# A change to a kernel

A Trainium2 kernel in raw Bass. Each change is traced through the code before it is run; then its result is given, and at the end why.

## The inputs

From the reference program:

~~~python
kernel_name = 'mk_gnn_ffn_d2_gnn_r16_3c8294'
~~~

The reference program's inputs, by name, type and shape:

~~~text
x: float32 [3125, 256]
src: int32 [53125]
dst: int32 [53125]
edge_type_3: int32 [53125]
edge_weight: float32 [53125]
L0_gnn_Win: float32 [256, 256]
L0_gnn_b_in: float32 [256]
L0_gnn_Wq: float32 [3, 256, 256]
L0_gnn_bq: float32 [3, 256]
L0_gnn_Wk: float32 [3, 256, 256]
L0_gnn_bk: float32 [3, 256]
L0_gnn_Wv: float32 [3, 256, 256]
L0_gnn_bv: float32 [3, 256]
L0_gnn_Eemb: float32 [3, 3, 256]
L0_gnn_Wo: float32 [3, 256, 256]
L0_gnn_bo: float32 [3, 256]
L0_gnn_ln_g: float32 [3, 256]
L0_gnn_ln_b: float32 [3, 256]
L0_gnn_W1: float32 [256, 256]
L0_gnn_b1: float32 [256]
L0_gnn_W2: float32 [256, 256]
L0_gnn_b2: float32 [256]
L0_ffn_router_w: float32 [32, 256]
L0_ffn_router_b: float32 [32]
L0_ffn_W1: float32 [32, 256, 64]
L0_ffn_b1: float32 [32, 64]
L0_ffn_W2: float32 [32, 64, 256]
L0_ffn_b2: float32 [32, 256]
L1_gnn_Ws: float32 [4, 256, 64]
L1_gnn_bs: float32 [4, 64]
L1_gnn_aw: float32 [4, 129]
L1_gnn_ab: float32 [4]
L1_ffn_Wr: float32 [256, 8]
L1_ffn_br: float32 [8]
L1_ffn_W1: float32 [8, 256, 512]
L1_ffn_b1: float32 [8, 512]
L1_ffn_W2: float32 [8, 512, 256]
L1_ffn_b2: float32 [8, 256]
L1_ffn_gamma: float32 [256]
L1_ffn_beta: float32 [256]
~~~

## The kernel

This version passes the check below. Parts that the changes do not touch are left out, as marked.

~~~python
from contextlib import ExitStack, contextmanager
import numpy as np
import concourse.bass as bass
from concourse import mybir
F32, BF16, I32 = mybir.dt.float32, mybir.dt.bfloat16, mybir.dt.int32
ALU = mybir.AluOpType
ACT = mybir.ActivationFunctionType
AX = mybir.AxisListType
P = 128
N, D, E = 3125, 256, 53125
H, DH, LAYERS = 4, 64, 3
W = 16
# ... lines 13 to 15 left out
BLOCKS = NP_ // W
CT = 5
CHUNKS = NODE_TILES // CT
CN = CT * P
# ... lines 20 to 22 left out
BT = 4
TILES = -(-(E // P + BLOCKS) // BT) * BT
BATCHES = TILES // BT
TG = -(-(TILES + BT) // P)
SETS = 6
FEW = 3
TYPES = 4
MARKS = W + TYPES
MC = HW + W
FR = DH + 1
HB = 32
# ... lines 34 to 46 left out
def phase(nc, title, *names):
# ... lines 48 to 57 left out
    flat = [s for x in sems.values() for s in (x if isinstance(x, list) else [x])]
# ... lines 59 to 62 left out
def batches(eng, first, last, peel, step):
    mid = (last - first - peel) // SETS
    for b in range(first, first + peel):
        step(b, b // SETS, b % SETS)
    b0 = first + peel
    if mid:
        with eng.Fori(0, mid) as i:
            for j in range(SETS):
                step(i * SETS + (b0 + j), i + (b0 + j) // SETS, (b0 + j) % SETS)
    for b in range(b0 + mid * SETS, last):
        step(b, b // SETS, b % SETS)
def after(b, k):
    return not isinstance(b, int) or b >= k
def bc(ap, axis, count):
    a = ap.unsqueeze(axis)
    shape = list(a.shape)
    shape[axis] = count
    return a.broadcast_to(shape)
def build(nc, t, out):
# ... lines 82 to 93 left out
    with ctx:
# ... lines 95 to 115 left out
        with nc.Fori(0, LAYERS) as layer:
            qkv(nc, t, sb, pb, locals(), layer)
            with ExitStack() as st:
                sums = sb("sums", (P, BLOCKS, MC), F32, st)
# ... lines 120 to 125 left out
        with ExitStack() as st:
            sums = sb("pooled", (P, BLOCKS, FR), F32, st)
# ... lines 128 to 134 left out
def edge_sort(nc, t, sb, pb, g):
# ... lines 136 to 138 left out
    with ExitStack() as st:
# ... lines 140 to 151 left out
        before = s("before", (P, P))
# ... lines 153 to 167 left out
        with ExitStack() as ps_st, phase(
# ... lines 169 to 202 left out
            def _(v):
                v.wait_ge(m.loaded, 160)
                v.tensor_single_scalar(blk[:, :], src[:, :], 4, ALU.logical_shift_right).then_inc(m.split, 1)
                v.tensor_single_scalar(loc[:, :], src[:, :], W - 1, ALU.bitwise_and).then_inc(m.split, 1)
# ... lines 207 to 231 left out
                v.tensor_tensor(t_base[:, :], t_end[:, :], tiles[:, :], ALU.subtract).then_inc(m.split, 1)
                v.wait_ge(m.split, 9)
                v.tensor_single_scalar(s_base[:, :], t_base[:, :], float(P), ALU.mult).then_inc(m.split, 1)
# ... lines 235 to 247 left out
        with phase(nc, "tables", "step", "stored", "loaded") as (block, m):
            tb = bc(tcol[:, :], 2, BLOCKS)
            @block.vector
            def _(v):
                v.tensor_tensor(cmp[:, 0, :, :], bc(t_end[:, :], 1, TG), tb, ALU.is_le).then_inc(m.step, 1)
                v.tensor_tensor(cmp[:, 1, :, :], bc(t_base[:, :], 1, TG), tb, ALU.is_equal).then_inc(m.step, 1)
                v.wait_ge(m.step, 2)
                v.tensor_reduce(cols[:, 0:2, :], cmp[:, :, :, :], axis=AX.X, op=ALU.add).then_inc(m.step, 1)
                v.wait_ge(m.step, 3)
                v.tensor_single_scalar(cols_i[:, :], cols[:, 0, :], float(BLOCKS - 1), ALU.min).then_inc(m.step, 1)
                v.tensor_scalar(cols[:, 2, :], cols[:, 1, :], -1.0, 1.0, ALU.mult, ALU.add).then_inc(m.step, 1)
# ... lines 259 to 278 left out
        with ExitStack() as ps_st, phase(
# ... lines 280 to 291 left out
            def _(v):
                def hot(i, j):
                    v.tensor_tensor(onehot[:, j, 0:GR, :], bc(iota_b[:, :], 1, GR),
                                    bc(blk_f[:, bass.ds(i * GR, GR)], 2, BLOCKS), ALU.is_equal).then_inc(m.hot[j], 1)
# ... lines 296 to 300 left out
                v.tensor_tensor(given[32:64, 0, :], s_base[32:64, :], given[32:64, 0, :], ALU.subtract).then_inc(m.given_ready, 1)
                hot(0, 0)
                def turn(it, j):
# ... lines 304 to 307 left out
                    v.tensor_tensor(given[32:64, 1 - j, :], total[32:64, j, 0:BLOCKS], given[32:64, 1 - j, :],
                                    ALU.subtract).then_inc(m.given_ready, 1)
                    v.wait_ge(m.hot[j], it + 1)
                    for k in range(GR):
                        v.wait_ge(m.prior[k], i + 1)
                        v.tensor_tensor_reduce(out=prod[:, k, :], in0=onehot[:, j, k, :],
                                               in1=taken[:, k, 0:BLOCKS], scale=1.0, scalar=0.0, op0=ALU.mult,
                                               op1=ALU.add, accum_out=pos[:, j, k:k + 1]).then_inc(m.ranked, 1)
                    v.tensor_scalar(beyond[:, j, :], blk_f[:, bass.ds(i * GR, GR)], float(BLOCKS) - 0.5,
                                    float(1 << 24), ALU.is_ge, ALU.mult).then_inc(m.step, 1)
# ... lines 318 to 325 left out
                    if after(it, 1):
                        v.wait_ge(m.written[j], it * (16 * GR))
                    v.scalar_tensor_tensor(idx[:, j, :], pos_i[:, j, 1, :], float(TILES), pos_i[:, j, 2, :],
                                           ALU.mult, ALU.add).then_inc(m.step, 1)
# ... lines 330 to 359 left out
            def _(pool):
                with pool.Fori(0, TURNS // 2) as it:
                    for j in range(2):
                        pool.wait_ge(m.idx_ready[j], it + 1)
                        pool.sem_inc(m.turn, 1)
                        for k in range(GR):
                            pool.indirect_dma_start(
                                slot_d, bass.IndirectOffsetOnAxis(ap=idx[:, j, k:k + 1], axis=0), rec_c[:, j, k, :], None,
# ... lines 368 to 371 left out
        with phase(nc, "slots", "loaded", "own_ready") as (block, m):
# ... lines 373 to 383 left out
            def _(v):
                v.memset(g["kv"][:, :, :, :], 0.0)
                v.wait_ge(m.loaded, 16)
                own = marks[:, :, 0:W]
                v.tensor_tensor(own, bc(iota_w[:, :], 1, TILES), bc(slot_rec[:, :, 1], 2, W), ALU.is_equal).then_inc(m.own_ready, 1)
                v.tensor_tensor(marks[:, :, W:MARKS], bc(iota_w[:, 0:TYPES], 1, TILES), bc(slot_rec[:, :, 2], 2, TYPES), ALU.is_equal)
                v.wait_ge(m.own_ready, 1)
                v.tensor_single_scalar(own, own, -1.0, ALU.add)
# ... lines 392 to 404 left out
def normalize(v, c, src, dst, stats, mv, std, rstd, eps, m):
# ... lines 406 to 414 left out
    v.reciprocal(rstd[:, :], std[:, :]).then_inc(m.ln_step, 1)
    v.wait_ge(m.ln_step, c * 4 + 3)
    for u in range(CT):
        last = v.tensor_scalar(dst[:, u, :], src(u), mv[:, u, 0:1], rstd[:, u:u + 1], ALU.subtract, ALU.mult)
# ... lines 419 to 424 left out
def hidden_in(nc, t, sb, pb, g):
    x, hid, ident, eps, x_d = g["x"], g["hid"], g["ident"], g["eps"], g["x_d"]
    with ExitStack() as st:
# ... lines 428 to 433 left out
        with phase(nc, "hid", "loaded", "turn", "ln_step", "std_ready", "banks_ready", "copied", "prod_ready", "stored+dve",
# ... lines 435 to 444 left out
            def _(v):
                v.wait_ge(m.loaded, 32)
                with v.Fori(0, CHUNKS) as c:
# ... lines 448 to 452 left out
                    for b in range(3):
                        n = min(2, CT - 2 * b)
                        v.wait_ge(m.prod_ready, c * 3 + (b + 1))
                        v.tensor_tensor(hid[:, bass.ds(c * CT + 2 * b, n), :],
                                        prod[:, b, 0:n * D].rearrange("p (u d) -> p u d", u=n),
                                        bc(b_in[:, :], 1, n), ALU.add).then_inc(m.stored, 1)
# ... lines 459 to 478 left out
def qkv(nc, t, sb, pb, g, layer):
    hid, ident, kv_d, q_d = g["hid"], g["ident"], g["kv_d"], g["q_d"]
    with ExitStack() as st:
# ... lines 482 to 489 left out
        with phase(nc, "qkv", "loaded", "hb_ready", "banks_ready", "copied+act", "kv_ready", "kv_rows+dve", "q_ready", "q_rows+act",
# ... lines 491 to 525 left out
            def _(act):
# ... lines 527 to 530 left out
                with act.Fori(0, CHUNKS) as c:
                    copy_transposed(act, c, banks, hT, m.banks_ready, m.copied)
                    act.wait_ge(m.q_stored, c * 16 + FREE)
                    for h in range(H):
                        for f in range(2):
                            r = h * 2 + f
                            act.wait_ge(m.q_ready, c * (2 * H) + (r + 1))
                            for a in range(2):
                                last = act.activation(
                                    qs[a * DH:(a + 1) * DH, f * (CB // 2):(f + 1) * (CB // 2), a, h * W:(h + 1) * W],
                                    q_ps[a * DH:(a + 1) * DH, r % 2, 0:HALF].rearrange("p (b w) -> p b w", w=W),
# ... lines 542 to 570 left out
def attention_edges(nc, t, sb, pb, g):
    ident, ident_big, slots, marks, kv = g["ident"], g["ident_big"], g["slots"], g["marks"], g["kv"]
    keep, tile_blk, kv_d, q_d, totals = (g[k] for k in ("keep", "tile_blk", "kv_d", "q_d", "sums"))
    GH = H * H
    with ExitStack() as st:
# ... lines 576 to 580 left out
        sel = s("sel", (P, FEW, BT, W), BF16)
        kT = s("kT", (P, BT, 2, P))
        own = s("own", (P, 2, BT, H, H))
        top = s("top", (P, 2, BT, H))
        low = s("low", (P, 2, BT, H, H))
        ex = s("ex", (P, 2, BT, H, H))
        z = s("z", (P, 2, BT, H))
        rz = s("rz", (P, 2, BT, H))
        att = s("att", (P, 2, BT, H, H))
        wgt = s("wgt", (P, 2, BT, GH, W))
        acc = s("acc", (P, FEW, BT, MC))
        kT_ps = pb(st, "kT_ps", (P, BT, 2, P))
        sc_ps = pb(st, "sc_ps", (P, 2, BT, GH * W))
        out_ps = pb(st, "out_ps", (P, 2, 512))
        with phase(nc, "ae", "idx_ready", "turn", f"kv_loaded*{SETS}", f"q_loaded*{FEW}", "const_ready", "sel_ready", "kT_ready", "kT_copied",
                   "scores_ready", "own_ready", "top_ready", "low_ready", "exp_ready", "z_ready", "rz_ready",
                   "att_ready", "weights_ready", "sums_ready", "acc_ready", "kept") as (block, m):
            @block.gpsimd
            def _(pool):
                def step(b, n, k):
                    if after(b, SETS):
                        pool.wait_ge(m.sums_ready, b - SETS + 1)
                        pool.sem_inc(m.turn, 1)
                    pool.tensor_copy(idx[:, k, :], slots[:, bass.ds(b * BT, BT), 0]).then_inc(m.idx_ready, 1)
                    pool.wait_ge(m.idx_ready, b + 1)
                    pool.sem_inc(m.turn, 1)
                    for u in range(BT):
                        pool.indirect_dma_start(
                            kv[:, k, u, :], None, kv_d, bass.IndirectOffsetOnAxis(ap=idx[:, k, u:u + 1], axis=0),
                            bounds_check=NP_ - 1, oob_is_err=False).then_inc(m.kv_loaded[k], 16)
                batches(pool, 0, BATCHES, SETS, step)
            @block.sync
            def _(sp):
                def step(b, n, k):
                    blocks = tile_blocks(nc, mybir.EngineType.SP, tile_blk, b)
                    if after(b, FEW):
                        sp.wait_ge(m.scores_ready, (b - FEW) * 2 + 2)
                    for u in range(BT):
                        sp.dma_start(q[:, k % FEW, u, :], q_d[bass.ds(blocks[u] * P, P), :]).then_inc(m.q_loaded[k % FEW], 16)
                batches(sp, 0, BATCHES, SETS, step)
            @block.scalar
            def _(act):
                def copies(b):
                    for f in range(2):
                        act.wait_ge(m.kT_ready, b * 2 + (f + 1))
                        act.activation(kT[:, 2 * f:2 * f + 2, :, :], kT_ps[:, 2 * f:2 * f + 2, :, :],
                                       ACT.Copy).then_inc(m.kT_copied, 1)
                def select(b, k):
                    if after(b, FEW):
                        act.wait_ge(m.sums_ready, b - FEW + 1)
                        act.sem_inc(m.turn, 1)
                    act.activation(typ[:, k % FEW, :, 0:TYPES], marks[:, bass.ds(b * BT, BT), W:MARKS], ACT.Copy).then_inc(m.sel_ready, 1)
                    act.activation(sel[:, k % FEW, :, :], marks[:, bass.ds(b * BT, BT), 0:W], ACT.Copy, bias=1.0).then_inc(m.sel_ready, 1)
                def keep_sums(b, k):
                    blocks = tile_blocks(nc, mybir.EngineType.Activation, tile_blk, b)
                    for u in range(BT):
                        if u == 0:
                            act.wait_ge(m.acc_ready, b * BT + BT)
# ... lines 639 to 651 stand in the diff
                copies(0)
                select(0, 0)
                batches(act, 0, BATCHES - 1, SETS, step)
                step(BATCHES - 1, None, (BATCHES - 1) % SETS)
                for b in range(BATCHES - LATE, BATCHES):
                    keep_sums(b, b % SETS)
            @block.vector
            def _(v):
                def accumulate(b, k, u):
                    prev = acc[:, k % FEW, u - 1, :] if u else acc[:, (k - 1) % FEW, BT - 1, :]
                    v.scalar_tensor_tensor(acc[:, k % FEW, u, :], prev, keep[:, bass.ds(b * BT + u, 1)],
                                           out_ps[:, k % 2, u * MC:(u + 1) * MC], ALU.mult, ALU.add).then_inc(m.acc_ready, 1)
                def acc_waits(b, k):
                    v.wait_ge(m.sums_ready, b + 1)
# ... lines 666 to 715 stand in the diff
                        v.wait_ge(m.acc_ready, b * BT + u)
                        accumulate(b, b % SETS, u)
            @block.tensor
            def _(pe):
                def transposes(b, n, k):
                    pe.wait_ge(m.kv_loaded[k], n * (16 * BT) + 16 * BT)
                    for u in range(BT):
                        for i in range(2):
                            last = pe.transpose(kT_ps[:, u, i, :], kv[:, k, u, i * P:(i + 1) * P], ident[:, :])
                        if u % 2:
                            last.then_inc(m.kT_ready, 1)
                def scores(b, n, k):
                    pe.wait_ge(m.q_loaded[k % FEW], n * (SETS // FEW * 16 * BT) + (k // FEW + 1) * 16 * BT)
                    for u in range(BT):
                        pe.matmul(sc_ps[:, k % 2, u, :], ident_big[:, :], bc(marks[:, bass.ds(b * BT + u, 1), 0:W].rearrange("p a w -> p (a w)"), 1, GH), start=True, stop=False)
                        if u % 2 == 0:
                            pe.wait_ge(m.kT_copied, b * 2 + (u // 2 + 1))
                        for i in range(2):
                            last = pe.matmul(sc_ps[:, k % 2, u, i * P:(i + 1) * P], kT[:, u, i, :], q[:, k % FEW, u, :],
                                             start=False, stop=i == 1)
                        if u % 2:
                            last.then_inc(m.scores_ready, 1)
                def sums(b, n, k):
                    for u in range(BT):
                        if u % 2 == 0:
                            pe.wait_ge(m.weights_ready, b * 2 + (u // 2 + 1))
                        o = out_ps[:, k % 2, u * MC:(u + 1) * MC]
                        for i in range(H):
                            pe.matmul(o[i % 2 * DH:(i % 2 + 1) * DH, 0:HW], kv[:, k, u, D + i * DH:D + (i + 1) * DH],
                                      wgt[:, k % 2, u, i * H:(i + 1) * H, :].rearrange("p h w -> p (h w)"),
                                      start=i < 2, stop=i >= 2)
                        if u == 0:
                            pe.wait_ge(m.sel_ready, b * 2 + 2)
                        last = pe.matmul(o[:, HW:MC], typ[:, k % FEW, u, :], sel[:, k % FEW, u, :], start=True, stop=True)
                    last.then_inc(m.sums_ready, 1)
                def step(b, n, k):
# ... lines 752 to 764 stand in the diff
        def s(name, shape, dt=F32):
            return sb("nu_" + name, shape, dt, st)
        wo, ee, ew, bo = s("wo", (P, H, D)), s("ee", (DH, H, 3)), s("ew", (3, D)), s("bo", (3, D))
        gam, bet = s("gam", (P, D)), s("bet", (P, D))
        sums, types = s("sums", (P, H, CN)), s("types", (3, CN))
        stats, mv, std, rstd = ln_buffers(s)
        y, yn = s("y", (P, CT, D)), s("yn", (P, CT, D))
        ew_ps, prod = pb(st, "ew_ps", (P, 512)), pb(st, "nu_prod", (P, 3, 512))
        with phase(nc, "nu", "loaded", "ew_ready", "ew_done", "sums_laid", "prod_ready+pe", "added+dve", "turn", "ln_step", "std_ready",
                   "scaled", "shifted", "done+act") as (block, m):
            @block.sync
            def _(sp):
                one = bass.ds(layer, 1)
                sp.dma_start(wo[:, :, :], t["Wo"][one].rearrange("a p h n -> p (a h) n")).then_inc(m.loaded, 16)
                sp.dma_start(ee[:, :, :], t["Ee"][one].rearrange("a p h n -> p (a h) n")).then_inc(m.loaded, 16)
                sp.dma_start(bo[:, :], t["bo"][one].rearrange("a p n -> p (a n)")).then_inc(m.loaded, 16)
                sp.dma_start(gam[:, :], t["ln_g"][one].rearrange("a p n -> p (a n)")).then_inc(m.loaded, 16)
                sp.dma_start(bet[:, :], t["ln_b"][one].rearrange("a p n -> p (a n)")).then_inc(m.loaded, 16)
            @block.tensor
            def _(pe):
                pe.wait_ge(m.loaded, 80)
                for h in range(H):
                    last = pe.matmul(ew_ps[0:3, 0:D], ee[:, h, :], wo[0:DH, h, :], start=h == 0, stop=h == H - 1)
                last.then_inc(m.ew_ready, 1)
                pe.wait_ge(m.ew_done, 1)
                with pe.Fori(0, CHUNKS) as c:
                    pe.wait_ge(m.sums_laid, c * 2 + 2)
                    pe.wait_ge(m.added, c * 3 + FREE)
                    for u in range(CT):
                        o = prod[:, u // 2, (u % 2) * D:(u % 2 + 1) * D]
                        for h in range(H):
                            pe.matmul(o, sums[:, h, u * P:(u + 1) * P], wo[:, h, :],
# ... lines 797 to 802 left out
            def _(v):
                v.wait_ge(m.loaded, 80)
                v.wait_ge(m.ew_ready, 1)
                v.tensor_tensor(ew[:, :], ew_ps[0:3, 0:D], bo[:, :], ALU.add).then_inc(m.ew_done, 1)
                with v.Fori(0, CHUNKS) as c:
# ... lines 808 to 815 left out
                    v.tensor_tensor(y[:, :, :], yn[:, :, :], bc(gam[:, :], 1, CT), ALU.mult).then_inc(m.scaled, 1)
                    v.wait_ge(m.scaled, c + 1)
                    v.wait_ge(m.done, c + FREE)
                    v.tensor_tensor(yn[:, :, :], y[:, :, :], bc(bet[:, :], 1, CT), ALU.add).then_inc(m.shifted, 1)
                    v.wait_ge(m.done, c + (1 + FREE))
            @block.scalar
            def _(act):
                with act.Fori(0, CHUNKS) as c:
                    act.wait_ge(m.prod_ready, c * 3 + FREE)
                    act.sem_inc(m.turn, 1)
                    act.activation(sums[:, :, :].rearrange("r h (b w) -> r b h w", w=W),
                                   totals[:, bass.ds(c * CB, CB), 0:HW].rearrange("r b (h w) -> r b h w", w=W),
                                   ACT.Copy).then_inc(m.sums_laid, 1)
                    act.activation(types[:, :].rearrange("r (b w) -> r b w", w=W), totals[0:3, bass.ds(c * CB, CB), HW:MC],
# ... lines 830 to 832 left out
                    act.activation(hid[:, bass.ds(c * CT, CT), :], yn[:, :, :], ACT.Relu).then_inc(m.done, 1)
def adjustment(nc, t, sb, pb, g):
    x, hid, ident, x_d = g["x"], g["hid"], g["ident"], g["x_d"]
    with ExitStack() as st:
# ... lines 837 to 841 left out
        with phase(nc, "ad", "loaded", "x_loaded", "hb_ready", "turn", "banks_ready", "copied+act", "u_ready", "relu_ready+act", "prod_ready+pe",
# ... lines 843 to 865 left out
            def _(v):
                v.wait_ge(m.loaded, 64)
                v.wait_ge(m.x_loaded, 16)
                with v.Fori(0, CHUNKS) as c:
                    v.wait_ge(m.added, c + FREE)
                    for b in range(3):
                        n = min(2, CT - 2 * b)
                        v.wait_ge(m.prod_ready, c * 3 + (b + 1 + FREE))
                        v.tensor_tensor(y[:, 2 * b:2 * b + n, :], prod[:, b, 0:n * D].rearrange("p (u d) -> p u d", u=n),
                                        bc(a2[:, :], 1, n), ALU.add).then_inc(m.biased, 1)
# ... lines 876 to 900 left out
def expert_ffn(nc, t, sb, pb, g):
    x, ident, ident_b, eps = g["x"], g["ident"], g["ident_b"], g["eps"]
    with ExitStack() as st:
# ... lines 904 to 910 left out
        lg, eq, best, first = s("lg", (P, CT, EX0)), s("eq", (P, CT, EX0)), s("best", (P, CT)), s("first", (P, CT))
# ... lines 912 to 917 left out
        with phase(nc, "ex", "loaded", "turn", "ln_step", "std_ready", "banks_ready", "copied", "logits_ready", "pick",
# ... lines 919 to 925 left out
            def _(v):
# ... lines 927 to 929 left out
                with v.Fori(0, CHUNKS) as c:
# ... lines 931 to 933 left out
                    v.tensor_tensor(lg[:, :, :], lg_ps[:, 0:CT * EX0].rearrange("p (u e) -> p u e", u=CT),
                                    bc(rb[:, :], 1, CT), ALU.add).then_inc(m.pick, 1)
                    v.wait_ge(m.pick, c * 5 + 1)
                    v.tensor_reduce(best[:, :], lg[:, :, :], axis=AX.X, op=ALU.max).then_inc(m.pick, 1)
                    v.wait_ge(m.pick, c * 5 + 2)
                    v.tensor_tensor(eq[:, :, :], lg[:, :, :], bc(best[:, :], 2, EX0), ALU.is_equal).then_inc(m.pick, 1)
                    v.wait_ge(m.pick, c * 5 + 3)
                    v.tensor_tensor(lg[:, :, :], eq[:, :, :], bc(iota[:, :], 1, CT), ALU.mult).then_inc(m.pick, 1)
                    v.wait_ge(m.pick, c * 5 + 4)
                    v.tensor_reduce(first[:, :], lg[:, :, :], axis=AX.X, op=ALU.min).then_inc(m.pick, 1)
                    v.wait_ge(m.pick, c * 5 + 5)
                    v.tensor_tensor(hot[:, :, :], bc(first[:, :], 2, EX0), bc(iota[:, :], 1, CT),
# ... lines 946 to 1010 left out
def features(nc, t, sb, pb, g):
    x, ident, eps, f_d, as_d = g["x"], g["ident"], g["eps"], g["f_d"], g["as_d"]
    with ExitStack() as st:
# ... lines 1014 to 1023 left out
        with phase(nc, "fe", "loaded", "turn", "ln_step", "std_ready", "banks_ready", "copied", "prod_ready", "biased+dve", "weighted",
# ... lines 1025 to 1042 left out
            def _(v):
                v.wait_ge(m.loaded, 64)
                v.wait_ge(m.ones_ready, 1)
                with v.Fori(0, CHUNKS) as c:
# ... lines 1047 to 1058 left out
                    for a, aw in enumerate((aws, awd)):
                        for u in range(CT):
                            last = v.tensor_tensor(tmp[:, a, u * H:(u + 1) * H, :], heads[:, u, :, 0:DH],
                                                   aw[:, :].rearrange("p (h d) -> p h d", h=H), ALU.mult)
                        last.then_inc(m.weighted, 1)
                    v.wait_ge(m.weighted, c * 2 + 1)
                    v.tensor_reduce(a_src[:, 0, :], tmp[:, 0, :, :], axis=AX.X, op=ALU.add).then_inc(m.rows_ready, 1)
                    v.wait_ge(m.weighted, c * 2 + 2)
                    v.tensor_reduce(row[:, :, H * FR:FROW], tmp[:, 1, :, :].rearrange("p (u h) d -> p u h d", h=H),
                                    axis=AX.X, op=ALU.add).then_inc(m.rows_ready, 1)
                    for a in range(2):
# ... lines 1070 to 1073 left out
                        v.tensor_tensor(rest, a_src[:, a, :], parts[:, a, :], ALU.subtract).then_inc(m.rows_ready, 1)
# ... lines 1075 to 1094 left out
def pooling_edges(nc, t, sb, pb, g):
    ident_big, slots, marks = g["ident_big"], g["slots"], g["marks"]
    keep, tile_blk, f_d, as_d, totals = (g[k] for k in ("keep", "tile_blk", "f_d", "as_d", "sums"))
    feat = g["kv"][:, :, :, 0:FROW]
    with ExitStack() as st:
# ... lines 1100 to 1105 left out
        sel = s("sel", (P, FEW, BT, W), BF16)
        edge = s("edge", (P, FEW, BT, H))
        own = s("own", (P, 2, BT, H))
        part = s("part", (P, 2, BT, H))
        low = s("low", (P, 2, BT, H))
        ex = s("ex", (P, 2, BT, H))
        wgt = s("wgt", (P, 2, BT, H, HB))
        acc = s("acc", (P, FEW, BT, FR))
        sc_ps, out_ps = pb(st, "pe_sc", (P, 2, 512)), pb(st, "pe_out", (P, 2, 512))
        with phase(nc, "pe", "loaded", "const_ready", "turn", "idx_ready", f"feat_loaded*{SETS}", f"src_loaded*{FEW}", "edge_step",
                   "sel_ready", "scores_ready", "own_ready", "part_ready", "sum_ready", "low_ready", "exp_ready", "weights_ready",
                   "sums_ready", "acc_ready", "kept") as (block, m):
            @block.gpsimd
            def _(pool):
                def step(b, n, k):
                    if after(b, SETS):
                        pool.wait_ge(m.sums_ready, b - SETS + 1)
                        pool.sem_inc(m.turn, 1)
                    pool.tensor_copy(idx[:, k, :], slots[:, bass.ds(b * BT, BT), 0]).then_inc(m.idx_ready, 1)
                    pool.wait_ge(m.idx_ready, b + 1)
                    pool.sem_inc(m.turn, 1)
                    for u in range(BT):
                        pool.indirect_dma_start(
                            feat[:, k, u, :], None, f_d, bass.IndirectOffsetOnAxis(ap=idx[:, k, u:u + 1], axis=0),
                            bounds_check=NP_ - 1, oob_is_err=False).then_inc(m.feat_loaded[k], 16)
                batches(pool, 0, BATCHES, SETS, step)
            @block.sync
            def _(sp):
                sp.dma_start(awe[:, :], t["aw_e"]).then_inc(m.loaded, 16)
                sp.dma_start(ab[:, :], t["ab"]).then_inc(m.loaded, 16)
                def step(b, n, k):
                    blocks = tile_blocks(nc, mybir.EngineType.SP, tile_blk, b)
                    if after(b, FEW):
                        sp.wait_ge(m.scores_ready, b - FEW + 1)
                    for u in range(BT):
                        sp.dma_start(a_src[:, k % FEW, u, :], as_d[:, bass.ds(blocks[u] * W, W), :].rearrange("a w h -> a (w h)")).then_inc(m.src_loaded[k % FEW], 16)
                batches(sp, 0, BATCHES, SETS, step)
            @block.scalar
            def _(act):
                def select(b, k):
                    if after(b, FEW):
                        act.wait_ge(m.weights_ready, b - FEW + 1)
                        act.sem_inc(m.turn, 1)
                    act.activation(sel[:, k % FEW, :, :], marks[:, bass.ds(b * BT, BT), 0:W], ACT.Copy, bias=1.0).then_inc(m.sel_ready, 1)
                def keep_sums(b, k):
                    blocks = tile_blocks(nc, mybir.EngineType.Activation, tile_blk, b)
                    for u in range(BT):
                        if u == 0:
                            act.wait_ge(m.acc_ready, b * BT + BT)
# ... lines 1155 to 1157 left out
                LATE = 3
                def step(b, n, k):
                    if not isinstance(b, int) or b + 1 < BATCHES:
                        select(b + 1, (k + 1) % SETS)
                    act.wait_ge(m.low_ready, b + 1)
                    act.activation(ex[:, k % 2, :, :], low[:, k % 2, :, :], ACT.Exp, scale=-1.0).then_inc(m.exp_ready, 1)
                    if after(b, LATE):
                        keep_sums(b - LATE, (k - LATE) % SETS)
                select(0, 0)
                batches(act, 0, BATCHES - 1, SETS, step)
# ... lines 1168 to 1171 left out
            def _(v):
                def edges(b, k):
                    v.tensor_tensor(part[:, k % 2, :, :], bc(slots[:, bass.ds(b * BT, BT), 1], 2, H),
                                    bc(awe[:, :], 1, BT), ALU.mult).then_inc(m.edge_step, 1)
                    v.wait_ge(m.edge_step, b * 2 + 1)
                    v.tensor_tensor(edge[:, k % FEW, :, :], part[:, k % 2, :, :], bc(ab[:, :], 1, BT), ALU.add).then_inc(m.edge_step, 1)
                def accumulate(b, k, u):
                    prev = acc[:, k % FEW, u - 1, :] if u else acc[:, (k - 1) % FEW, BT - 1, :]
                    v.scalar_tensor_tensor(acc[:, k % FEW, u, :], prev, keep[:, bass.ds(b * BT + u, 1)],
                                           out_ps[:, k % 2, u * FR:(u + 1) * FR], ALU.mult, ALU.add).then_inc(m.acc_ready, 1)
                def acc_waits(b, k):
                    v.wait_ge(m.sums_ready, b + 1)
                    if after(b, FEW):
                        v.wait_ge(m.kept, (b - FEW) * BT + BT)
                def step(b, n, k):
                    j = k % 2
                    v.wait_ge(m.scores_ready, b + 1)
                    v.tensor_reduce(own[:, j, :, :].rearrange("p u h -> p (u h)"),
                                    sc_ps[:, j, 0:BT * HW].rearrange("p (x w) -> p x w", w=W),
                                    axis=AX.X, op=ALU.max).then_inc(m.own_ready, 1)
                    if not isinstance(b, int) or b + 1 < BATCHES:
                        edges(b + 1, (k + 1) % SETS)
                    v.wait_ge(m.own_ready, b + 1)
                    v.wait_ge(m.feat_loaded[k], n * (16 * BT) + 16 * BT)
                    v.tensor_tensor(part[:, j, :, :], own[:, j, :, :], feat[:, k, :, H * FR:FROW], ALU.add).then_inc(m.part_ready, 1)
                    old = after(b, 2)
                    if old:
                        bo, ko = b - 2, (k - 2) % SETS
                        acc_waits(bo, ko)
                        v.wait_ge(m.acc_ready, bo * BT)
                        accumulate(bo, ko, 0)
                    v.wait_ge(m.part_ready, b + 1)
                    v.wait_ge(m.edge_step, b * 2 + 2)
                    v.tensor_tensor(own[:, j, :, :], part[:, j, :, :], edge[:, k % FEW, :, :], ALU.add).then_inc(m.sum_ready, 1)
                    if old:
                        v.wait_ge(m.acc_ready, bo * BT + 1)
                        accumulate(bo, ko, 1)
                    v.wait_ge(m.sum_ready, b + 1)
                    v.tensor_scalar(low[:, j, :, :], own[:, j, :, :], 1.0 / 20.0, 0.0, ALU.mult, ALU.max).then_inc(m.low_ready, 1)
                    for u in (2, 3):
                        if old:
                            v.wait_ge(m.acc_ready, bo * BT + u)
                            accumulate(bo, ko, u)
                    v.wait_ge(m.exp_ready, b + 1)
                    v.wait_ge(m.sel_ready, b + 1)
                    v.tensor_tensor(wgt[:, j, :, :, 0:W], bc(ex[:, j, :, :], 3, W), bc(sel[:, k % FEW, :, :], 2, H),
                                    ALU.mult).then_inc(m.weights_ready, 1)
                v.memset(acc[:, :, :, :], 0.0).then_inc(m.const_ready, 1)
                v.memset(wgt[:, :, :, :, :], 0.0).then_inc(m.const_ready, 1)
# ... lines 1221 to 1226 left out
                for b in (BATCHES - 2, BATCHES - 1):
                    acc_waits(b, b % SETS)
                    for u in range(BT):
                        v.wait_ge(m.acc_ready, b * BT + u)
                        accumulate(b, b % SETS, u)
            @block.tensor
            def _(pe):
                def scores(b, n, k):
# ... lines 1235 to 1240 left out
                    last.then_inc(m.scores_ready, 1)
                def sums(b, n, k):
                    pe.wait_ge(m.weights_ready, b + 1)
                    pe.wait_ge(m.feat_loaded[k], n * (16 * BT) + 16 * BT)
                    for u in range(BT):
                        for h in range(H):
                            last = pe.matmul(out_ps[h * HB:(h + 1) * HB, k % 2, u * FR:(u + 1) * FR], wgt[:, k % 2, u, h, :],
                                             feat[:, k, u, h * FR:(h + 1) * FR], start=True, stop=True)
                    last.then_inc(m.sums_ready, 1)
                def step(b, n, k):
                    scores(b, n, k)
                    if after(b, 1):
                        sums(b - 1, n if k else n - 1, (k - 1) % SETS)
# ... lines 1254 to 1256 left out
def pooled_nodes(nc, t, sb, pb, g):
    x, hid, eps, totals, p_d, valid, node_sum = (g[k] for k in ("x", "hid", "eps", "sums", "p_d", "valid", "node_sum"))
    with ExitStack() as st:
        def s(name, shape, dt=F32):
            return sb("pn_" + name, shape, dt, st)
        sums = s("sums", (P, 2, CT, H, FR))
# ... lines 1263 to 1266 left out
        with phase(nc, "pn", "laid", "sums_loaded*2", "turn", "padding_ready", "step", "added+dve", "ln_step",
                   "std_ready", "kept+act", "cols_ready+pe", "cols_added+dve") as (block, m):
            @block.sync
            def _(sp):
                with nc.allow_non_contiguous_dma("rows of a head"):
                    for head in range(H):
                        sp.dma_start(p_d.rearrange("b w h c -> w h b c")[:, head, :, :],
                                     totals[head * HB:head * HB + W, :, :]).then_inc(m.laid, 16)
# ... lines 1275 to 1288 left out
            def _(v):
                v.memset(node_sum[:, :], 0.0).then_inc(m.padding_ready, 1)
                v.tensor_scalar(padding[:, :], valid[:, :], -1.0, 1.0, ALU.mult, ALU.add).then_inc(m.padding_ready, 1)
                v.wait_ge(m.padding_ready, 2)
                def step(c, b):
                    v.wait_ge(m.sums_loaded[b], c // 2 * 16 + 16)
                    v.tensor_tensor(total[:, :, :], sums[:, b, :, :, DH], bc(padding[:, bass.ds(c * CT, CT)], 2, H),
                                    ALU.add).then_inc(m.step, 1)
                    v.wait_ge(m.step, c * 3 + 1)
                    v.reciprocal(inv[:, :, :], total[:, :, :]).then_inc(m.step, 1)
                    v.wait_ge(m.step, c * 3 + 2)
                    for u in range(CT):
                        last = v.tensor_tensor(y[:, u, :].rearrange("p (h d) -> p h d", h=H), sums[:, b, u, :, 0:DH],
                                               bc(inv[:, u, :], 2, DH), ALU.mult)
                    last.then_inc(m.step, 1)
                    v.wait_ge(m.step, c * 3 + 3)
                    xc = x[:, bass.ds(c * CT, CT), :]
                    v.tensor_tensor(xc, xc, y[:, :, :], ALU.add).then_inc(m.added, 1)
                    v.wait_ge(m.added, c + (1 + FREE))
                    v.wait_ge(m.kept, c + FREE)
                    v.wait_ge(m.cols_ready, c + FREE)
                    v.sem_inc(m.turn, 1)
                    normalize(v, c, lambda u: x[:, bass.ds(c * CT + u, 1), :].rearrange("p a d -> p (a d)"),
                              xn, stats, mv, std, rstd, eps, m)
                    v.wait_ge(m.cols_ready, c + (1 + FREE))
                    v.tensor_tensor(node_sum[:, :], node_sum[:, :], col_ps[:, 0:2], ALU.add).then_inc(m.cols_added, 1)
                    v.wait_ge(m.cols_added, c + (1 + FREE))
# ... lines 1316 to 1327 left out
def routed_ffn(nc, t, sb, pb, g, out):
    x, hid, ident, eps, node_sum = (g[k] for k in ("x", "hid", "ident", "eps", "node_sum"))
    with ExitStack() as st:
# ... lines 1331 to 1340 left out
        with ExitStack() as ps_st, phase(nc, "ro", "loaded", "ones_ready", "logits_ready", "step", "exp_ready", "picked", "weights_ready",
# ... lines 1342 to 1358 left out
            def _(pe):
# ... lines 1360 to 1364 left out
                pe.wait_ge(m.weights_ready, 2)
                pe.matmul(ws_ps[:, 0:2], ones[0:1, :], wts[0:1, :], start=True, stop=True).then_inc(m.spread_ready, 1)
            @block.scalar
            def _(act):
                for n, (src, dst, neg, tot) in enumerate(((0, 1, 0, 1), (4, 5, 2, 3))):
                    act.wait_ge(m.step, 2 if n == 0 else 9)
                    act.activation(r[0:1, dst, :], r[0:1, src, :], ACT.Exp, bias=c1[0:1, neg:neg + 1],
                                   accum_out=c1[0:1, tot:tot + 1]).then_inc(m.exp_ready, 1)
                act.wait_ge(m.step, 21)
                act.activation(c1[0:1, 10:11], c1[0:1, 9:10], ACT.Exp).then_inc(m.exp_ready, 1)
# ... lines 1375 to 1379 left out
            def _(v):
                done = [0]
                def then(ins):
                    done[0] += 1
                    ins.then_inc(m.step, 1)
                    v.wait_ge(m.step, done[0])
# ... lines 1386 to 1394 left out
                v.wait_ge(m.exp_ready, 1)
# ... lines 1396 to 1403 left out
                v.wait_ge(m.exp_ready, 2)
# ... lines 1405 to 1416 left out
                v.wait_ge(m.exp_ready, 3)
                then(v.tensor_single_scalar(one(11), one(10), 1.0, ALU.add))
                then(v.reciprocal(one(12), one(11)))
                v.tensor_copy(wts[0:1, 0:1], one(12)).then_inc(m.weights_ready, 1)
                v.tensor_tensor(wts[0:1, 1:2], one(12), one(10), ALU.mult).then_inc(m.weights_ready, 1)
# ... lines 1422 to 1433 left out
        with phase(nc, "rf", "loaded", "hb_ready", "turn", "banks_ready", "copied+act", "h_ready", "gelu_ready+act", "prod_ready+pe",
# ... lines 1435 to 1483 left out
            def _(v):
                v.wait_ge(m.loaded, 32)
                with v.Fori(0, CHUNKS) as c:
                    for b in range(3):
                        n = min(2, CT - 2 * b)
                        v.wait_ge(m.prod_ready, c * 3 + (b + 1 + FREE))
                        v.tensor_tensor(y[:, 2 * b:2 * b + n, :], prod[:, b, 0:n * D].rearrange("p (u d) -> p u d", u=n),
                                        bc(bias[:, 0, :], 1, n), ALU.add).then_inc(m.biased, 1)
# ... lines 1492 to 1497 left out
                    v.tensor_tensor(z[:, :, :], y[:, :, :], bc(gam[:, :], 1, CT), ALU.mult).then_inc(m.scaled, 1)
                    v.wait_ge(m.scaled, c + 1)
                    v.tensor_tensor(y[:, :, :], z[:, :, :], bc(bet[:, :], 1, CT), ALU.add).then_inc(m.shifted, 1)
# ... lines 1501 to 1566 left out
~~~

## The check

Each version is built for the chip and then run in the instruction-level simulator with its race detector on. The run must end, and the outputs must be finite and agree with the reference within bounds. A version can fail by a data race, a semaphore race, a deadlock, NaN or inf, wrong values, a read of memory that it has not written, or a refusal by the build. The simulator fills memory that was never written with NaN and refuses most reads of bytes that still belong to an earlier tile.

## Change 1, to the kernel above

~~~diff
--- before.py
+++ after.py
@@ -639,13 +639,14 @@
                         act.wait_ge(m.kept, b * BT + u)
                         act.sem_inc(m.turn, 1)
                         act.activation(totals[:, bass.ds(blocks[u], 1), :], acc[:, k % FEW, u:u + 1, :], ACT.Copy).then_inc(m.kept, 1)
-                LATE = 3
+                LATE = 4
                 def step(b, n, k):
                     if not isinstance(b, int) or b + 1 < BATCHES:
                         copies(b + 1)
-                        select(b + 1, (k + 1) % SETS)
                     act.wait_ge(m.low_ready, b + 1)
                     act.activation(ex[:, k % 2, :, :, :], low[:, k % 2, :, :, :], ACT.Exp).then_inc(m.exp_ready, 1)
+                    if not isinstance(b, int) or b + 1 < BATCHES:
+                        select(b + 1, (k + 1) % SETS)
                     if after(b, LATE):
                         keep_sums(b - LATE, (k - LATE) % SETS)
                 act.wait_ge(m.const_ready, 1)
@@ -666,50 +667,56 @@
                     if after(b, FEW):
                         v.wait_ge(m.kept, (b - FEW) * BT + BT)
                 def step(b, n, k):
-                    j = k % 2
-                    for f in range(2):
-                        v.wait_ge(m.scores_ready, b * 2 + (f + 1))
-                        v.tensor_reduce(own[:, j, 2 * f:2 * f + 2, :, :].rearrange("p u g h -> p (u g h)"),
-                                        sc_ps[:, j, 2 * f:2 * f + 2, :].rearrange("p u (x w) -> p (u x) w", w=W),
-                                        axis=AX.X, op=ALU.max).then_inc(m.own_ready, 1)
-                    v.wait_ge(m.own_ready, b * 2 + 2)
-                    v.tensor_reduce(top[:, j, :, :], own[:, j, :, :, :].rearrange("p u g h -> p u h g"),
-                                    axis=AX.X, op=ALU.max).then_inc(m.top_ready, 1)
-                    v.wait_ge(m.top_ready, b + 1)
-                    v.tensor_tensor(low[:, j, :, :, :], own[:, j, :, :, :], bc(top[:, j, :, :], 2, H),
-                                    ALU.subtract).then_inc(m.low_ready, 1)
-                    old = after(b, 2)
+                    new, old, done = b < BATCHES if isinstance(b, int) else True, after(b, 1), after(b, 3)
+                    j, jo, ko, bd, kd = k % 2, (k - 1) % 2, (k - 1) % SETS, b - 3, (k - 3) % SETS
+                    def running(u):
+                        if done:
+                            if u == 0:
+                                acc_waits(bd, kd)
+                            v.wait_ge(m.acc_ready, bd * BT + u)
+                            accumulate(bd, kd, u)
+                    def best(f):
+                        if new:
+                            v.wait_ge(m.scores_ready, b * 2 + (f + 1))
+                            v.tensor_reduce(own[:, j, 2 * f:2 * f + 2, :, :].rearrange("p u g h -> p (u g h)"),
+                                            sc_ps[:, j, 2 * f:2 * f + 2, :].rearrange("p u (x w) -> p (u x) w", w=W),
+                                            axis=AX.X, op=ALU.max).then_inc(m.own_ready, 1)
+                    best(0)
                     if old:
-                        bo, ko = b - 2, (k - 2) % SETS
-                        acc_waits(bo, ko)
-                        v.wait_ge(m.acc_ready, bo * BT)
-                        accumulate(bo, ko, 0)
-                    v.wait_ge(m.exp_ready, b + 1)
-                    v.tensor_reduce(z[:, j, :, :], ex[:, j, :, :, :].rearrange("p u g h -> p u h g"),
-                                    axis=AX.X, op=ALU.add).then_inc(m.z_ready, 1)
+                        v.wait_ge(m.exp_ready, b)
+                        v.tensor_reduce(z[:, jo, :, :], ex[:, jo, :, :, :].rearrange("p u g h -> p u h g"),
+                                        axis=AX.X, op=ALU.add).then_inc(m.z_ready, 1)
+                    running(0)
+                    best(1)
                     if old:
-                        v.wait_ge(m.acc_ready, bo * BT + 1)
-                        accumulate(bo, ko, 1)
-                    v.wait_ge(m.z_ready, b + 1)
-                    v.reciprocal(rz[:, j, :, :], z[:, j, :, :]).then_inc(m.rz_ready, 1)
+                        v.wait_ge(m.z_ready, b)
+                        v.reciprocal(rz[:, jo, :, :], z[:, jo, :, :]).then_inc(m.rz_ready, 1)
+                    running(1)
+                    if new:
+                        v.wait_ge(m.own_ready, b * 2 + 2)
+                        v.tensor_reduce(top[:, j, :, :], own[:, j, :, :, :].rearrange("p u g h -> p u h g"),
+                                        axis=AX.X, op=ALU.max).then_inc(m.top_ready, 1)
                     if old:
-                        v.wait_ge(m.acc_ready, bo * BT + 2)
-                        accumulate(bo, ko, 2)
-                    v.wait_ge(m.rz_ready, b + 1)
-                    v.tensor_tensor(att[:, j, :, :, :], ex[:, j, :, :, :], bc(rz[:, j, :, :], 2, H),
-                                    ALU.mult).then_inc(m.att_ready, 1)
+                        v.wait_ge(m.rz_ready, b)
+                        v.tensor_tensor(att[:, jo, :, :, :], ex[:, jo, :, :, :], bc(rz[:, jo, :, :], 2, H),
+                                        ALU.mult).then_inc(m.att_ready, 1)
+                    running(2)
+                    if new:
+                        v.wait_ge(m.top_ready, b + 1)
+                        v.tensor_tensor(low[:, j, :, :, :], own[:, j, :, :, :], bc(top[:, j, :, :], 2, H),
+                                        ALU.subtract).then_inc(m.low_ready, 1)
+                    running(3)
                     if old:
-                        v.wait_ge(m.acc_ready, bo * BT + 3)
-                        accumulate(bo, ko, 3)
-                    v.wait_ge(m.att_ready, b + 1)
-                    v.wait_ge(m.sel_ready, b * 2 + 2)
-                    for f in range(2):
-                        v.tensor_tensor(wgt[:, j, 2 * f:2 * f + 2, :, :],
-                                        bc(att[:, j, 2 * f:2 * f + 2, :, :].rearrange("p u g h -> p u (g h)"), 3, W),
-                                        bc(sel[:, k % FEW, 2 * f:2 * f + 2, :], 2, GH), ALU.mult).then_inc(m.weights_ready, 1)
+                        v.wait_ge(m.att_ready, b)
+                        v.wait_ge(m.sel_ready, b * 2)
+                        for f in range(2):
+                            v.tensor_tensor(wgt[:, jo, 2 * f:2 * f + 2, :, :],
+                                            bc(att[:, jo, 2 * f:2 * f + 2, :, :].rearrange("p u g h -> p u (g h)"), 3, W),
+                                            bc(sel[:, ko % FEW, 2 * f:2 * f + 2, :], 2, GH), ALU.mult).then_inc(m.weights_ready, 1)
                 v.memset(acc[:, FEW - 1, BT - 1, :], 0.0)
                 v.memset(typ[:, :, :, :], 0.0).then_inc(m.const_ready, 1)
                 batches(v, 0, BATCHES, SETS, step)
+                step(BATCHES, None, BATCHES % SETS)
                 for b in (BATCHES - 2, BATCHES - 1):
                     acc_waits(b, b % SETS)
                     for u in range(BT):
@@ -752,13 +759,14 @@
                     scores(b, n, k)
                     if not isinstance(b, int) or b + 1 < BATCHES:
                         transposes(b + 1, n + 1 if k == SETS - 1 else n, (k + 1) % SETS)
-                    if after(b, 1):
-                        sums(b - 1, None, (k - 1) % SETS)
+                    if after(b, 2):
+                        sums(b - 2, None, (k - 2) % SETS)
                 pe.wait_ge(m.const_ready, 1)
                 transposes(0, 0, 0)
-                batches(pe, 0, BATCHES - 1, 1, step)
+                batches(pe, 0, BATCHES - 1, 3, step)
                 step(BATCHES - 1, (BATCHES - 1) // SETS, (BATCHES - 1) % SETS)
-                sums(BATCHES - 1, None, (BATCHES - 1) % SETS)
+                for b in (BATCHES - 2, BATCHES - 1):
+                    sums(b, None, b % SETS)
 def node_update(nc, t, sb, pb, g, layer):
     hid, eps, totals = g["hid"], g["eps"], g["sums"]
     with ExitStack() as st:
~~~

### Trace

1. The diff, hunk by hunk, all in `attention_edges`.
- ScalarE: `LATE` goes from 3 to 4, and `select(b + 1)` moves after the Exp. It touches `typ`, `sel`, `totals`, `sel_ready`, `kept`.
- VectorE: step b now does max/top/low of batch b, z/rz/att/wgt of batch b-1 and `accumulate` of batch b-3. One extra `step(BATCHES, ...)` is added. The tail over `(BATCHES - 2, BATCHES - 1)` stays. It touches `acc`, `out_ps`, `sc_ps`, `wgt`, `acc_ready`.
- TensorE: `sums` lags by 2 instead of 1, peel goes from 1 to 3, and the tail runs two `sums`.

2. Constants. `NP_` is left out. `CT = 5` must divide `NODE_TILES`, and 3125 nodes need 25 tiles, which gives 3200 rows and `BLOCKS` = 200. `E // P` = 415, `TILES` = ceil(615/4)·4 = 616, `BATCHES` = 154. Below, B = 154. The cycles found depend only on offsets between batches.

3. Is every batch accumulated once? Step b accumulates b-3 for b ≥ 3. Steps 0..153 cover batches 0..150, `step(154)` covers 151, and the tail covers 152 and 153. `acc_ready` reaches 616, as `keep_sums(153)` needs. The count is complete. In `step(154)`, `new` is false and `old` finishes batch 153.

4. Do the peels keep `after` true inside the loops? ScalarE peels 6 ≥ 4, VectorE peels 6 ≥ 3, TensorE peels 3 ≥ 2. TensorE: mid = (153 - 3)//6 = 25, b0 = 3, k = (3 + j) % 6, n = i + (3 + j)//6, which agrees with b % 6 and b // 6. The indices hold.

5. Program order per engine, where V, A and T name the steps.
- V(b): best0 [`scores_ready` ≥ 2b+1], z(b-1) [`exp_ready` ≥ b], `acc_waits(b-3)` [`sums_ready` ≥ b-2, and for b-3 ≥ 3 `kept` ≥ (b-6)·4+4], acc0, best1 [`scores_ready` ≥ 2b+2], ..., low(b), acc3, wgt(b-1) [`sel_ready` ≥ 2b].
- A(b): copies(b+1) [`kT_ready` ≥ 2b+3, 2b+4], Exp(b) [`low_ready` ≥ b+1], select(b+1) [for b+1 ≥ 3, `sums_ready` ≥ b-1], keep_sums(b-4) [`acc_ready` ≥ (b-4)·4+4].
- T(b): scores(b) [`kT_copied` 2b+1, 2b+2], transposes(b+1), sums(b-2) [`weights_ready` ≥ 2b-3, 2b-2; `sel_ready` ≥ 2b-2].

6. Is there a cycle in the steady state? V(b) needs scores(b) from T(b), Exp(b-1) from A(b-1), sums(b-3) from T(b-1), keep_sums(b-6) from A(b-2), and select(b-1) from A(b-2). A(b) needs transposes(b+1) from T(b), low(b) from V(b), sums(b-2) from T(b), and batch b-4 accumulated in V(b-1). T(b) needs copies(b) at the start of A(b-1), wgt(b-2) from the end of V(b-1), and select(b-2) from A(b-3). T(b+1) needs copies(b+1) at the head of A(b), behind A(b-1), which needs only T(b-1), V(b-1) and T(b)'s transposes. The order T(b), V(b), A(b) satisfies all of them. GpSimd's load of batch b+1 waits `sums_ready` ≥ b-4, and SyncE waits on scores(b-3), both earlier.

7. The tail. V(154) needs Exp(153) from A(153), sums(151) from T(153), and `kept` ≥ 148·4+4 from keep_sums(148) in A(152). The tail `acc_waits(152)` needs sums(152), which needs wgt(152) from V(153), and keep_sums(149) in A(153). `acc_waits(153)` needs sums(153) after V(154) and keep_sums(150), the first of ScalarE's tail, which waits on batch 150 from V(153). All are met, so a deadlock is excluded.

8. `out_ps` has two slots, `k % 2`. sums(c) overwrites the slot that accumulate(c-2) reads. Before the change, sums(c) waited on wgt(c) at the end of V(c), where batch c-2 had been accumulated. Now sums(c) waits on wgt(c) at the end of V(c+1), and V(c+1) accumulates c+1-3 = c-2 before wgt. The offset is preserved, and `v.wait_ge(m.acc_ready, bd * BT + u)` with wgt issued after acc3 gives the same chain. For c = 153, wgt comes in V(154) after batch 151.

9. `sc_ps` also has two slots. scores(b) in T(b) overwrites slot b % 2, last read by best(0) and best(1) of batch b-2 in V(b-2). What orders them? Before the change, T(b-1) ran sums(b-2), waiting on wgt(b-2) in V(b-2). Now T(b-1) runs sums(b-3), waiting on wgt(b-3), which is issued at the end of V(b-2), after `v.wait_ge(m.own_ready, b * 2 + 2)`. That covers b ≥ 3. For b = 2, T(1) runs no `sums`, since `after(1, 2)` is false. The first matmul of scores(2), `pe.matmul(sc_ps[:, k % 2, u, :], ident_big..., start=True)`, follows T(1) and `q_loaded` only.

10. Following b = 2. TensorE's waits before that matmul are these, with the same kinds of wait for batches 0 and 1. T(1) waits `kT_copied` ≥ 3, 4, from copies(1) at the head of A(0), which precedes `act.wait_ge(m.low_ready, 1)`. `kv_loaded[2]` is issued by GpSimd with no wait, since 2 < `SETS`. `q_loaded[2]` is issued by SyncE with no wait, since 2 < `FEW`. None of these depends on VectorE, apart from `const_ready` at the start. `pe.wait_ge(m.kT_copied, 5)` would order it through A(1), behind Exp(0) and low(0), but it stands after the u = 0 mask matmul. So the write to `sc_ps[:, 0, 0, :]` in T(2) is unordered with best(0) of V(0), which reads `sc_ps[:, 0, 0:2, :]`. In the passing code T(1) ran sums(0), waiting on `weights_ready` ≥ 1, which closed this. The Trainium skill, PSUM — Partial Sum Buffer, states that a TensorE write and a VectorE read on the same bank and quadrant at once raise a collision and return wrong data. This is a write-after-read race on the same bytes.

11. Batch 3: T(2) runs sums(0), waiting on wgt(0) at the end of V(1), after best of batch 1, so slot 1 is covered.

12. Other buffers.
- `kT`: copies(b+1) waits on transposes(b+1), which follow scores(b) on TensorE, where matmuls complete in order.
- `sel`/`typ`, 3 slots: select(b+1) overwrites batch b-2 after `sums_ready` ≥ b-1, that is sums(b-2), which follows wgt(b-2).
- `ex`: Exp(b) overwrites b-2 after low(b), and att(b-2) ran in V(b-1).
- `low`: low(b) overwrites b-2, whose Exp V(b-1) waited on.
- `wgt`: wgt(b-1) in V(b) overwrites b-3 after `acc_waits` saw sums(b-3).
- `acc`: slot reuse waits on `kept` for batch bd-3.
- `kv`: GpSimd waits on sums(b-6).
Each is closed by the wait named.

13. No deadlock, and the steady-state slots stay ordered. One fault remains: at batch 2 the mask matmul into `sc_ps` slot 0 has no chain to the VectorE reads of batch 0. The ordering is missing on every schedule, and it is met in the first layer. The race detector is expected to report it as a data race in PSUM before any value is compared.

Verdict before the run: it fails with a data race (chance of passing: 7 in 100).

### Result

The version failed with a data race.

~~~text
PsumBankConflict: PSUM bank conflict (core 0): PE WRITE(sc_ps) and the earlier DVE READ(sc_ps) both use PSUM bank 2, partitions 0-31, and nothing orders them: the earlier instruction is DVE instruction #1870 and engine PE is only synchronized with DVE instructions through #1869.
Prior Instruction I-3359 : DVE TensorReduce wait:S[ae_scores_ready0]>=1 out=[dt.float32@ae_own_set:[[128, 128], [1, 32]]] in=[dt.float32@sc_ps_set:[[2048, 128], [16, 32], [1, 16]]] op=AluOpType.max axis=AxisListType.X  update:S[ae_own_ready0]++1
Current Instruction I-4095 :  PE Matmult wait:S[ae_q_loaded2]>=64 out=[dt.float32@sc_ps_set:[[2048, 128], [1, 256]]] in=[dt.bfloat16@marks_set+160:[[12320, 128], [0, 16], [1, 16]], dt.bfloat16@ident_big_set:[[128, 128], [1, 128]]] start_tensor_calc=True stop_tensor_calc=False tile_size=(128, 128) tile_position=(0, 0) 
~~~

## Trying a fix

Steps 9 and 10 found this fault: the PE write (I-4095, behind `S[ae_q_loaded2]>=64`) is the batch 2 mask matmul. DVE #1870 (I-3359, `S[ae_scores_ready0]>=1`) is `best(0)` of batch 0, and PE is synchronized only through #1869. TensorE needs `own_ready` for batch b - 2.

~~~diff
--- before.py
+++ after.py
@@ -734,4 +734,6 @@
                 def scores(b, n, k):
                     pe.wait_ge(m.q_loaded[k % FEW], n * (SETS // FEW * 16 * BT) + (k // FEW + 1) * 16 * BT)
+                    if after(b, 2):
+                        pe.wait_ge(m.own_ready, (b - 2) * 2 + 2)
                     for u in range(BT):
                         pe.matmul(sc_ps[:, k % 2, u, :], ident_big[:, :], bc(marks[:, bass.ds(b * BT + u, 1), 0:W].rearrange("p a w -> p (a w)"), 1, GH), start=True, stop=False)
~~~

Both reads of the slot by batch b - 2 increment `own_ready`, so the new wait puts them before the first overwrite, also at b = 2. `V(b - 2)` needs nothing from `T(b)`, so no cycle arises. Later increments of `own_ready` follow the counted ones on VectorE, which excludes a semaphore race. The remaining risk is a second fault hidden by the first in the untested lags of 2 and 3; the count checks show none. Chance of passing: 88 in 100.

The patched version passed the check.

The run confirms that the one added wait ends the conflict and that no second fault shows in the simulator; the patched version was not run on a chip. The patch cures the fault. It gives up the chance for the first mask matmul of batch 2 to start before both reduces of batch 0 are done. From batch 3 on, `weights_ready` already implied that order. The whole change is kept.

## Why change 1 failed

The rule comes from the Trainium skill, PSUM — Partial Sum Buffer: two engines on one bank and quadrant need a semaphore between them. Before the change the `weights_ready` wait of `sums(0)` in step 1, which followed both reduces of batch 0, protected the slot. A chip is exposed too, depending on timing (not run): an overlap raises `PSUM_COLLISION`, and an early matmul overwrites unread scores.

The trace in hindsight. Steps 9 and 10 decided it: they found that step 1 on TensorE lost its `sums` and named the pair that the message reports. One clause of step 6 is false as worded: A(b-1) does not need T(b)'s transposes. Its `copies(b)` waits on the transposes of batch b, which T(b-1) issues; T(b)'s transposes are needed by `copies(b + 1)` in A(b). The conclusion of no cycle stands. Step 10 says that GpSimd issues the load of batch 2 with no wait; it does wait for its own `idx_ready`, which does not depend on VectorE, so the finding stands.

Step 2 rested on the left-out `NP_`; the `marks` row of 12320 = 616·20 in the message confirms `TILES` = 616. Step 8 closed `out_ps` partly by likeness to the old chain, with no wait on the fourth `accumulate`; the patched version keeps those lines and passes in the simulator. "Met in the first layer" in step 13 is likely, but the message names no layer. The trace named no second fault, and the run of the patched version showed none.

To carry over. When a pipeline stage is delayed by one more batch, list the slot reuses that its waits ordered as a side effect, and run the first trips by hand: the `after` guard now skips the stage on one more trip, and a double-buffered slot may be rewritten right after that trip.
